# A change to a kernel

A Trainium2 kernel in raw Bass. Each change is traced through the code before it is run; then its result is given, and at the end why.

## The inputs

The reference program's inputs, by name, type and shape:

~~~text
x: float32 [50000, 128]
src: int32 [25000]
dst: int32 [25000]
edge_attr_64: float32 [25000, 64]
edge_weight: float32 [25000]
L0_gnn_W1: float32 [128, 128]
L0_gnn_b1: float32 [128]
L0_gnn_W2: float32 [128, 128]
L0_gnn_b2: float32 [128]
L1_gnn_Wqk: float32 [128, 128]
L1_gnn_bqk: float32 [128]
L1_gnn_Wv: float32 [128, 128]
L1_gnn_bv: float32 [128]
L1_gnn_Wo: float32 [128, 128]
L1_gnn_bo: float32 [128]
L1_gnn_gamma: float32 [128]
L1_gnn_beta: float32 [128]
L2_gnn_We1: float32 [320, 32]
L2_gnn_be1: float32 [32]
L2_gnn_We2: float32 [32, 128]
L2_gnn_be2: float32 [128]
L2_gnn_Wn1: float32 [256, 64]
L2_gnn_bn1: float32 [64]
L2_gnn_Wn2: float32 [64, 128]
L2_gnn_bn2: float32 [128]
L3_gnn_W: float32 [128, 128]
L3_gnn_b: float32 [128]
L3_gnn_gamma: float32 [128]
L3_gnn_beta: float32 [128]
~~~

## The kernel

This version passes the check below. Parts that the changes do not touch are left out, as marked.

~~~python
import math
from contextlib import ExitStack, contextmanager
import concourse.bass as bass
from concourse import mybir
F32 = mybir.dt.float32
BF16 = mybir.dt.bfloat16
F16 = mybir.dt.float16
I32 = mybir.dt.int32
ALU = mybir.AluOpType
ACT = mybir.ActivationFunctionType
AX_X = mybir.AxisListType.X
P = 128
D = 128
N = 50000
E = 25000
HEDGES = 10000
G = 4
NT = 200
# ... lines 19 to 21 left out
NHI, LO_BITS, NLO = 98, 9, 512
NN = NHI * NLO
# ... lines 24 to 30 left out
ZERO = 3200
XC = 2560
# ... lines 33 to 39 stand in the diff
K_LAST = K_EDGE + NT
# ... lines 41 to 49 left out
def pipeline(eng, n, parts, slots=2):
# ... lines 51 to 71 left out
def bounded(eng, count, *parts):
    with eng.Fori(0, count - 1, 2) as i:
        for part in parts:
            part(i, 0)
            part(i + 1, 1)
def bounded_from(eng, first, count, *parts):
    with eng.Fori(first, count - 1, 2) as i:
        for part in parts:
            part(i, 0)
            part(i + 1, 1)
# ... lines 82 to 114 left out
def build(nc, t, debug):
    root = ExitStack()
    with root:
# ... lines 118 to 123 stand in the diff
        sum_d = dram("sum_d", (NGE * P, G * P))
        src_d = dram("src_d", (EP,))
# ... lines 126 to 132 left out
        def sb(name, shape, dt=F32, ctx=root):
            return ctx.enter_context(nc.sbuf_tensor(f"{name}_{stage[0]}", shape, dt))
        def sem(name):
            return nc.alloc_semaphore(f"{name}_{stage[0]}")
# ... lines 137 to 141 left out
        K = sb("K", [P, K_COLS])
        ident = K[:, K_ID:K_ID + P]
        last_row = K[:, K_LAST:K_LAST + 1]
        edge_no = K[:, K_EDGE:K_EDGE + NT]
# ... lines 146 to 150 left out
        dstI = sb("dstI", [P, NT], I32)
# ... lines 152 to 155 left out
        ginv_dst = sb("ginv_dst", [P, NT])
        rg_dst = sb("rg_dst", [P, NT])
# ... lines 158 to 160 left out
        he_last = [sb("he_last0", [P, D]), sb("he_last1", [P, D])]
# ... lines 162 to 166 left out
        W = {n: sb("w_" + n, [P, D]) for n in
             ("W1", "W2", "Wvo", "We1a", "We1b", "We1c", "We2", "Wn1a", "Wn1b", "Wn2", "W3")}
        Wscore = sb("Wscore", [P, D + 1])
        urow = sb("urow", [1, 2 * TW])
        R = {n: sb("r_" + n, [P, D]) for n in ("b1", "b2", "bo", "bvo", "gamma", "beta", "bgamma", "bbeta", "b3")}
        C = {n: sb("c_" + n, [P, 1]) for n in ("be1", "be2", "bn1", "bqk", "bv")}
# ... lines 173 to 175 left out
        bank = [root.enter_context(nc.psum_tensor(f"bank{i}", [P, 512], F32)) for i in range(8)]
        passed = {n: sem("passed_" + n) for n in ("pool", "dve", "act", "pe", "sp")}
        def hold(name, eng, s, value):
            eng.wait_ge(s, value)
            eng.sem_inc(passed[name], 1)
        def rows_of(table, g, width, first=0):
# ... lines 182 to 222 left out
        def gather(pool, out, table, index, s):
            pool.indirect_dma_start(out=out, out_offset=None, in_=table,
                                    in_offset=bass.IndirectOffsetOnAxis(ap=index, axis=0)).then_inc(s, 16)
        def groups_of_low(eng):
            return eng.value_load(low_groups[0:1, 0:1], min_val=4, max_val=NGE)
        def steps_behind(eng):
            return eng.value_load(low_groups[0:1, 1:2], min_val=2, max_val=NH - 20)
        def pre_count(g, s, dmas):
            return (g - s) * (8 * dmas) + 16 * dmas
        with phase() as c:
# ... lines 233 to 235 left out
            rows = sb("rows", [NT // 2, 3, 2, P], I32, c)
            rowsF = sb("rowsF", [NT // 2, 4, 2, P], F32, c)
            wq, wv, wo, wqT, wvT = (sb(f"ld_{n}", [P, D], F32, c) for n in ("q", "v", "o", "qT", "vT"))
            tmpF, nextF = (sb(n, [P, NT], F32, c) for n in ("tmpF", "nextF"))
# ... lines 240 to 242 left out
            before = sb("before", [NT // 2, 2], I32, c)
# ... lines 244 to 248 left out
            deg = {n: sb("deg_" + n, [NHI, NLO], F32, c) for n in ("s", "h", "d")}
            a = {n: sb("a_" + n, [NHI, NLO], F32, c) for n in ("x", "y", "w", "root")}
# ... lines 251 to 258 stand in the diff
            mask = combine = sb("mask", [P, 2, G, G * P], F32, c)
# ... lines 260 to 271 left out
            add = sb("add", [P, 2, G, D], F32, c)
            junk = sb("junk", [P, G * P], F32, c)
            later = sb("later", [P, 3, G], F32, c)
# ... lines 275 to 286 stand in the diff
                    "loads", "zeroed", "zero_ready", "vec", "columns_ps", "columns_in", "weights_ps", "act_link", "rows_out",
                    "x_copied", "hot_ready", "lows_ready", "hot_used", "deg_ready", "root_ready", "totals_ready", "offsets_ps",
                    "meta_ready", "meta_out", "groups_ready", "cols_ready", "cols_ps", "set_up", "firsts_ready"))
            ms_in = [sem(f"ms_in{s}") for s in range(2)]
            q = [{n: sem(f"c{conv}_{n}") for n in (
# ... lines 292 to 295 left out
            er_in, bc_in, sums_out, sums_back, bcd_in, bcs_in = (
                [[sem(f"c{conv}_{n}{s}") for s in range(2)] for conv in range(2)]
                for n in ("er_in", "bc_in", "sums_out", "sums_back", "bcd_in", "bcs_in"))
            group_sums, he_bank, comb_bank, side = [bank[3], bank[4]], [bank[3], bank[4]], [bank[5], bank[6]], bank[7]
# ... lines 300 to 309 left out
            plan = [(wq[:, :], t["L1_gnn_Wqk"]), (wv[:, :], t["L1_gnn_Wv"]), (wo[:, :], t["L1_gnn_Wo"]),
# ... lines 311 to 321 left out
            plan += [(R[dst][:, :], t[n].partition_broadcast(P)) for dst, n in
                     (("b1", "L0_gnn_b1"), ("b2", "L0_gnn_b2"), ("bo", "L1_gnn_bo"), ("gamma", "L1_gnn_gamma"),
# ... lines 324 to 331 stand in the diff
            with nc.Block() as block:
                @block.sync
                def _(sp):
                    for dst, src in first_plan:
                        sp.dma_start(dst, src, allow_slow_non_contiguous=True).then_inc(first_loads, 16)
                    sp.dma_start(K0[:, :], t["consts"][:, K_COLS:K_COLS + Z_COLS]).then_inc(k0_in, 16)
                    for dst, src in plan[10:20]:
                        sp.dma_start(dst, src, allow_slow_non_contiguous=True).then_inc(loads, 16)
# ... lines 340 to 342 left out
                    for dst, src in plan[20:]:
                        sp.dma_start(dst, src, allow_slow_non_contiguous=True).then_inc(loads, 16)
                    sp.wait_ge(groups_ready, 1)
                    n = groups_of_low(sp)
                    sp.wait_ge(set_up, 1)
# ... lines 348 to 352 left out
                    def stages(conv):
# ... lines 354 to 365 left out
                        def load_back(g, s):
# ... lines 367 to 373 left out
                            sp.dma_start(bcs[:, s, :], src_d[bass.ds(g * (G * P), G * P)].partition_broadcast(P)).then_inc(
# ... lines 375 to 386 stand in the diff
                            store_sums(i - 2, 0)
# ... lines 388 to 391 left out
                        store_sums(n - 2, 0)
# ... lines 393 to 409 stand in the diff
                    nc.gpsimd.memset(base[:, :], math.e)
                    nc.gpsimd.memset(eps[:, :], EPS).then_inc(zero_ready, 1)
                    nc.gpsimd.memset(high_rows[:, :, :], 1.0).then_inc(zero_ready, 1)
                    nc.gpsimd.memset(carry[:, :, :, :], 0.0).then_inc(zero_ready, 1)
                    nc.gpsimd.memset(meta[:, :, :], 0.0).then_inc(zero_ready, 1)
                    pool.wait_ge(src_ready, 1)
                    def gathering(conv):
                        e = q[conv]
                        def gathers(g, s):
                            pool.wait_ge(e["h_ready"], g + 1)
                            nc.gpsimd.tensor_copy(ix[:, s, :], srcI[:, bass.ds(g * G, G)]).then_inc(e["ix_ready"], 1)
                            hold("pool", pool, e["ix_ready"], g + 1)
# ... lines 422 to 430 stand in the diff
                    pool.wait_ge(groups_ready, 1)
                    n = groups_of_low(pool)
                    pool.wait_ge(set_up, 1)
# ... lines 434 to 459 left out
                def _(pe):
                    pe.wait_ge(first_loads, 16 * len(first_plan))
# ... lines 462 to 466 left out
                    last.then_inc(columns_ps, 1)
# ... lines 468 to 486 stand in the diff
                    def sources(ready, b, of_low=False):
                        pe.wait_ge(hot_ready, ready)
                        pe.wait_ge(lows_ready, ready)
                        for j in range(G):
                            last = nc.tensor.matmul(bank[0][0:NHI, :], hot[:, b, j, 0:NHI], lows[:, b, j, :], start=False, stop=False,
                                                    skip_group_check=True)
                            if of_low:
                                last = nc.tensor.matmul(bank[1][0:NHI, :], hot[:, b, j, NHI:], lows[:, b, j, :], start=False,
                                                        stop=False, skip_group_check=True)
                        last.then_inc(hot_used, 1)
                    def destinations(ready, b):
                        pe.wait_ge(col_ready, ready)
                        for j in range(G):
                            last = nc.tensor.matmul(bank[2][0:NHI, :], hot[:, b, j, 0:NHI], lows[:, b, j, :], start=False, stop=False,
                                                    skip_group_check=True)
                        last.then_inc(col_used, 1)
                    def stages(conv):
# ... lines 504 to 507 left out
                        def sums(g, s):
# ... lines 509 to 516 left out
                            last.then_inc(e["sums_ps"], 1)
# ... lines 518 to 525 stand in the diff
                        if conv == 0:
                            bounded(pe, n, sums)
                        else:
# ... lines 529 to 534 stand in the diff
                            nc.tensor.matmul(side[:, D:D + 1], edge_cols[:, 1, :], ones[:, 0:1], start=True, stop=True)
                        nc.tensor.matmul(side[:, 0:D], edgesT[:, :, :].rearrange("p b r -> p (b r)"), weight[conv][:, :], start=True,
# ... lines 537 to 551 left out
                        def combined(g, s):
                            pe.wait_ge(e["he_ready"], g + 2)
                            pe.wait_ge(e["combine_ready"], g + 3)
                            pe.wait_ge(e["add_ready"], g + 1)
# ... lines 556 to 558 left out
                                                            he[:, s, k, :], start=k == 0, stop=k == j)
# ... lines 560 to 592 stand in the diff
                                last = nc.tensor.matmul(side[:, 256:256 + D],
# ... lines 594 to 600 stand in the diff
                    stages(0)
                    stages(1)
                @block.scalar
                def _(act):
                    act.preload_act_table(ACT.Sqrt)
                    act.sem_inc(q[0]["h_ready"], 2)
                    act.sem_inc(lows_ready, 3)
# ... lines 608 to 627 stand in the diff
                            last = nc.scalar.activation(lows[:, b, j, :], iota[:, :], ACT.Sign,
                                                        bias=split["ls"][:, bass.ds(at * G + j, 1)])
                        last.then_inc(lows_ready, 1)
                    def stages(conv):
# ... lines 632 to 636 left out
                        act.sem_inc(e["add_ready"], 2)
                        def relus(g, s):
                            if conv == 0:
                                signs(g * 2, 4, g, 5)
                                act.wait_ge(e["mixed"], g + 1)
                                nc.scalar.activation(root[:, s, :], tmp[:, s, 2, :], ACT.Sqrt, bias=eps[:, :],
                                                     scale=1.0 / D).then_inc(e["rooted"], 1)
                            act.wait_ge(e["scaled"], g + 1)
                            act.wait_ge(e["sums_ps"], g + 1)
                            if conv == 0:
                                for j in range(G):
                                    last = nc.scalar.activation(h[:, s, j, :], er[:, s, j, :], ACT.Relu, bias=nb[:, s, j:j + 1],
                                                                scale=rs[:, s, j:j + 1])
# ... lines 650 to 654 left out
                        def sums(g, s):
                            act.wait_ge(e["sums_ps"], g + 3)
                            hold("act", act, sums_out[conv][s], (g - s) * 8 + 16)
                            nc.scalar.activation(edgesT[:, 0, bass.ds(g, 1)], group_sums[s][:, 0:1], ACT.Copy)
# ... lines 659 to 664 stand in the diff
                            for j in range(G):
                                last = nc.scalar.activation(he[:, s, j, :], he_bank[j // 2][:, (j % 2) * TW:(j % 2) * TW + D], ACT.Copy,
                                                            scale=binv[:, s, j:j + 1])
                            last.then_inc(e["he_ready"], 1)
                        def additions(g, s):
                            act.wait_ge(e["comb_ps"], g + 3)
                            hold("act", act, e["landed"], g + 1)
                            if conv == 0:
                                last = nc.scalar.activation(add[:, s, :, :], comb_bank[s][:, :].rearrange("p (j f) -> p j f", j=G),
                                                            ACT.Copy)
                            else:
                                for j in range(G):
                                    last = nc.scalar.activation(add[:, s, j, :], comb_bank[s][:, j * P:(j + 1) * P], ACT.Copy,
# ... lines 678 to 684 stand in the diff
                                signed(g, s, 0)
                            additions(g, s)
# ... lines 687 to 700 stand in the diff
                def _(dve):
                    count = [0]
                    def link(ins):
                        count[0] += 1
                        ins.then_inc(vec, 1)
                        dve.wait_ge(vec, count[0])
# ... lines 707 to 714 left out
                    dve.sem_inc(col_ready, 3)
                    dve.wait_ge(first_loads, 16 * len(first_plan))
                    nc.vector.tensor_copy(rowsF[:, 0:3, :, :], rows[:, :, :, :]).then_inc(columns_in, 1)
                    dve.wait_ge(columns_ps, 1)
                    nc.vector.tensor_copy(srcI[:, :], columns[0]).then_inc(src_ready, 1)
# ... lines 720 to 741 left out
                    def halves(whole, hi, lo):
                        link(nc.vector.tensor_single_scalar(tmpI[:, :], whole[:, :], LO_BITS, ALU.arith_shift_right))
                        link(nc.vector.tensor_copy(split[hi][:, 0:NT], tmpI[:, :]))
                        link(nc.vector.tensor_single_scalar(tmpI[:, :], whole[:, :], NLO - 1, ALU.bitwise_and))
                        link(nc.vector.tensor_copy(split[lo][:, 0:NT], tmpI[:, :]))
# ... lines 747 to 751 left out
                    link(nc.vector.tensor_scalar(cnt[:, :], cnt[:, :], -5.0, float(NH), ALU.mult, ALU.add))
# ... lines 753 to 766 stand in the diff
                        link(nc.vector.tensor_copy(out_row[:, :], nextF[:, :]))
                        link(nc.vector.tensor_scalar(tmpF[:, :], dstF[:, 1:NT + 1], float(N), None, ALU.is_lt))
# ... lines 769 to 773 left out
                    def sources(k, b, at, free, of_low=False):
                        dve.wait_ge(hot_used, k + free)
                        for j in range(G):
                            for part, hi in enumerate(("hs", "hl") if of_low else ("hs",)):
                                last = nc.vector.tensor_scalar(hot[:, b, j, part * NHI:(part + 1) * NHI], iota[:, 0:NHI],
                                                               split[hi][:, bass.ds(at * G + j, 1)], None, ALU.is_equal)
                        last.then_inc(hot_ready, 1)
                    def destinations(k, b, free):
                        dve.wait_ge(col_used, k + free)
                        for j in range(G):
                            at = bass.ds(k * G + j, 1)
# ... lines 785 to 809 stand in the diff
                        dve.wait_ge(root_ready, 1)
                        link(nc.vector.reciprocal(a["root"][:, :], a["root"][:, :]))
                        link(nc.vector.tensor_tensor(a["w"][:, :], a["w"][:, :], a["root"][:, :], ALU.mult))
# ... lines 813 to 825 stand in the diff
                        link(nc.vector.tensor_copy(deg["d"][:, :], bank[2][0:NHI, :]))
                        link(nc.vector.memset(a["y"][:, :], 1.0))
                        link(nc.vector.tensor_tensor_scan(z, a["y"][:, :], deg["d"][:, :], 0.0, ALU.mult, ALU.add))
                        nc.vector.tensor_copy(totals[:, :], z[:, NLO - 1:NLO]).then_inc(totals_ready, 1)
# ... lines 830 to 838 left out
                        link(nc.vector.tensor_scalar(a["x"][:, :], node[:, :], float(N), None, ALU.is_lt))
                        link(nc.vector.tensor_scalar(a["y"][:, :], a["y"][:, :], -1.0, 1.0, ALU.mult, ALU.add))
# ... lines 841 to 847 stand in the diff
                    def stages(conv):
# ... lines 849 to 869 left out
                        def scales(g, s):
                            dve.wait_ge(e["rooted"], g + 1)
                            nc.vector.reciprocal(rs[:, s, :], root[:, s, :]).then_inc(e["inverted"], 1)
                            dve.wait_ge(e["inverted"], g + 1)
# ... lines 874 to 889 stand in the diff
# ... lines 890 to 907 left out
                            if conv == 0:
# ... lines 909 to 925 stand in the diff
# ... lines 926 to 929 left out
                            if conv == 0:
# ... lines 931 to 940 left out
                                nc.vector.tensor_tensor(later[:, 2, :], dump[:, :], now, ALU.subtract).then_inc(e["later_link"], 1)
# ... lines 942 to 958 left out
                        def inverted(g, s):
                            dve.wait_ge(e["he_ps"], g + 3)
                            for b in range(2):
                                last = nc.vector.tensor_tensor(
                                    binv[:, s, 2 * b:2 * b + 2], he_bank[b][:, D:D + TW + 1:TW],
                                    counts[:, bass.ds(g * G + 2 * b, 2)], ALU.add)
                            last.then_inc(e["count_link"], 1)
                            dve.wait_ge(e["count_link"], g + 1)
                            nc.vector.reciprocal(binv[:, s, :], binv[:, s, :]).then_inc(e["binv_ready"], 1)
# ... lines 968 to 977 stand in the diff
                                addressed(g - 1, 1 - s)
                            counted(g, s)
                            inverted(g, s)
# ... lines 981 to 983 left out
# ... lines 984 to 1008 stand in the diff
# ... lines 1009 to 1013 left out
        S = 4
# ... lines 1015 to 1618 left out
        with phase() as c:
# ... lines 1620 to 1622 left out
            B = 2 * G
# ... lines 1624 to 1968 left out
~~~

## The check

Each version is built for the chip and then run in the instruction-level simulator with its race detector on. The run must end, and the outputs must be finite and agree with the reference within bounds. A version can fail by a data race, a semaphore race, a deadlock, NaN or inf, wrong values, a read of memory that it has not written, or a refusal by the build. The simulator fills memory that was never written with NaN and refuses most reads of bytes that still belong to an earlier tile.

## Change 1, to the kernel above

~~~diff
--- before.py
+++ after.py
@@ -33,7 +33,7 @@
 TW = 132
 RW = 260
 EPS = 1e-5
-M_ONE, M_INDEX, M_GINV, M_Q, M_BARE, M_ROOT, M_DINV, M_CHIGH = range(8)
+M_ONE, M_INDEX, M_GINV, M_Q, M_BARE, M_ROOT = range(6)
 V_SUM, V_COUNT = 2 * D, 2 * D + 1
 K_ID = 0
 K_EDGE = K_ID + P
@@ -118,6 +118,7 @@
         def dram(name, shape):
             return nc.dram_tensor(name, shape, F32, kind="ExternalOutput" if debug else "Internal").ap()
         meta_d = dram("meta_d", (NN, 8))
+        dc_d = dram("dc_d", (NN, 2))
         sum1_d = dram("sum1_d", (ZERO * (NGE + 12), D))
         x1_d = dram("x1_d", (2 * XC * (NGE + 6), D))
         n_d = dram("n_d", (NN, XW))
@@ -251,8 +252,8 @@
             a["z"] = sb("a_z", [NHI, NLO + 1], F32, c)
             totals = sb("totals", [NHI, 1], F32, c)
             meta = sb("meta", [NHI, NLO, 8], F32, c)
-            low = sb("low", [P, NT], F32, c)
-            last_low = sb("last_low", [P, NT], F32, c)
+            low = ginv_dst
+            last_low = rg_dst
             bc, bcd, bcs = (sb(n, [P, 2, G * P], F32, c) for n in ("bc", "bcd", "bcs"))
             ix = sb("ix", [P, 2, G], I32, c)
             er, h = (sb(n, [P, 2, G, D], F32, c) for n in ("er", "h"))
@@ -275,12 +276,13 @@
             to = sb("to", [P, 2, G], I32, c)
             to_all = sb("to_all", [P, NT], I32, c)
             dump = sb("dump", [P, G], F32, c)
-            ms = sb("ms", [P, 2, G, 8], F32, c)
+            ms = sb("ms", [P, 2, G, 2], F32, c)
+            dc = sb("dc", [NHI, NLO, 2], F32, c)
             dinv = sb("dinv", [P, NT], F32, c)
             last_cols = sb("last_cols", [P, 2 * G], F32, c)
             weight = [W["W1"], W["W2"]]
-            first_loads, k0_in, src_ready, col_ready, col_used = (sem(n) for n in (
-                "first_loads", "k0_in", "src_ready", "col_ready", "col_used"))
+            first_loads, k0_in, src_ready, col_ready, col_used, low_in, dc_ready, dc_out = (sem(n) for n in (
+                "first_loads", "k0_in", "src_ready", "col_ready", "col_used", "low_in", "dc_ready", "dc_out"))
             loads, zeroed, zero_ready, vec, columns_ps, columns_in, weights_ps, act_link, rows_out, x_copied, \
                 hot_ready, lows_ready, hot_used, deg_ready, root_ready, totals_ready, offsets_ps, meta_ready, meta_out, \
                 groups_ready, cols_ready, cols_ps, set_up, firsts_ready = (sem(n) for n in (
@@ -324,8 +326,10 @@
                       ("beta", "L1_gnn_beta"), ("bgamma", "L3_gnn_gamma"), ("bbeta", "L3_gnn_beta"), ("b3", "L3_gnn_b"))]
             def pieces(ap, rows=4):
                 return ap.rearrange("(a b c) f -> b a (c f)", a=2, c=rows)
-            def clear(eng, first, count, rows=4):
-                eng.dma_start(pieces(sum1_d[bass.ds(first, count), :], rows), pieces(t["x"][N:N + count, :], rows)).then_inc(zeroed, 16)
+            def clear(eng, first, count, rows=5):
+                zeros = meta[0:80, 0:rows * (D // 8), :].rearrange("p l m -> p (l m)")
+                eng.dma_start(sum1_d[bass.ds(first, count), :].rearrange("(p b c) f -> p b (c f)", p=80, c=rows),
+                              zeros.unsqueeze(1).to_broadcast([80, count // (80 * rows), rows * D])).then_inc(zeroed, 16)
             def copy_x(eng, to_first, from_first, count):
                 eng.dma_start(pieces(x1_d[bass.ds(to_first, count), :]), pieces(t["x"][bass.ds(from_first, count), :])).then_inc(
                     x_copied, 16)
@@ -375,12 +379,15 @@
                                 bcs_in[conv][s], 16)
                         def behind(i, b):
                             if conv == 0:
-                                clear(sp, n * ZERO + (i * (ZERO // 5) + 6 * ZERO), ZERO // 5)
+                                clear(sp, n * ZERO + (i * (ZERO // 5) + 6 * ZERO), ZERO // 5, 4)
                             else:
                                 copy_x(sp, n * (2 * XC) + i * (2 * XC // 5), ((n * 5 + i) % NH) * (2 * XC // 5), 2 * XC // 5)
+                        if conv == 0:
+                            sp.wait_ge(zero_ready, 4)
                         load_bc(0, 0)
                         load_bc(1, 1)
                         if conv == 0:
+                            clear(sp, 4 * ZERO, ZERO)
                             clear(sp, 5 * ZERO, ZERO)
                         with sp.Fori(2, n - 1, 2) as i:
                             load_bc(i, 0)
@@ -393,17 +400,22 @@
                         store_sums(n - 1, 1)
                         bounded(sp, m, behind)
                         bounded_from(sp, 2, n, load_back)
-                        sp.wait_ge(meta_ready, conv + 1)
-                        sp.dma_start(meta_d.rearrange("(p l) m -> p (l m)", p=NHI),
-                                     meta[:, :, :].rearrange("p l m -> p (l m)")).then_inc(meta_out, 16)
-                        if conv == 0:
+                        if conv == 1:
+                            sp.wait_ge(meta_ready, 1)
+                            sp.dma_start(meta_d.rearrange("(p l) m -> p (l m)", p=NHI),
+                                         meta[:, :, :].rearrange("p l m -> p (l m)")).then_inc(meta_out, 16)
+                        else:
+                            sp.wait_ge(dc_ready, 1)
+                            sp.dma_start(dc_d.rearrange("(p l) m -> p (l m)", p=NHI),
+                                         dc[:, :, :].rearrange("p l m -> p (l m)")).then_inc(dc_out, 16)
                             sp.wait_ge(firsts_ready, 1)
                             sp.dma_start(first_d.rearrange("(a r p) -> r a p", a=2, p=P), firsts[:, :, :]).then_inc(rows_out, 16)
                     stages(0)
                     stages(1)
                     hold("sp", sp, zeroed, n * 16 + m * 16 + 96)
                     hold("sp", sp, x_copied, n * 16 + m * 16)
-                    sp.wait_ge(meta_out, 32)
+                    sp.wait_ge(meta_out, 16)
+                    sp.wait_ge(dc_out, 16)
                     sp.wait_ge(rows_out, 48)
                 @block.gpsimd
                 def _(pool):
@@ -422,9 +434,9 @@
                             for j in range(G):
                                 gather(pool, er[:, s, j, :], t["x"] if conv == 0 else sum1_d[0:NN + G * P, :], ix[:, s, j:j + 1], er_in[conv][s])
                             if conv == 1:
-                                pool.wait_ge(meta_out, 16)
+                                pool.wait_ge(dc_out, 16)
                                 for j in range(G):
-                                    gather(pool, ms[:, s, j, :], meta_d, ix[:, s, j:j + 1], ms_in[s])
+                                    gather(pool, ms[:, s, j, :], dc_d, ix[:, s, j:j + 1], ms_in[s])
                         return gathers
                     gathering(0)(0, 0)
                     gathering(0)(1, 1)
@@ -468,19 +480,21 @@
                     pe.wait_ge(cols_ready, 1)
                     nc.tensor.matmul(side[:, 300:301], ones, cnt[:, :], start=True, stop=True)
                     nc.tensor.matmul(side[:, 301:302], edge_cols[:, 0, :], ones[:, 0:1], start=True, stop=True).then_inc(cols_ps, 1)
-                    pe.wait_ge(loads, 16 * len(plan))
-                    nc.tensor.transpose(bank[4][:, 0:D], wq[:, :], ident)
-                    nc.tensor.transpose(bank[4][:, D:2 * D], wv[:, :], ident).then_inc(weights_ps, 1)
-                    pe.wait_ge(act_link, 1)
-                    nc.tensor.matmul(bank[5][:, 0:D], wqT[:, :], wqT[:, :], start=True, stop=True)
-                    nc.tensor.matmul(bank[5][:, D:D + 1], wqT[:, :], C["bqk"][:, :], start=True, stop=True)
-                    nc.tensor.matmul(bank[5][0:1, 256:256 + D], C["bqk"][:, :], wqT[:, :], start=True, stop=True)
-                    nc.tensor.matmul(bank[5][0:1, 256 + D:256 + D + 1], C["bqk"][:, :], C["bqk"][:, :], start=True, stop=True)
                     pe.wait_ge(groups_ready, 1)
-                    nc.tensor.matmul(bank[7][:, 0:D], wvT[:, :], wo[:, :], start=True, stop=True)
-                    nc.tensor.matmul(bank[7][:, D:2 * D], C["bv"][:, :].to_broadcast([P, P]), wo[:, :], start=True,
-                                     stop=True).then_inc(weights_ps, 1)
+                    def weight_products():
+                        nc.tensor.transpose(bank[5][:, 0:D], wq[:, :], ident)
+                        nc.tensor.transpose(bank[5][:, D:2 * D], wv[:, :], ident).then_inc(weights_ps, 1)
+                        pe.wait_ge(act_link, 1)
+                        nc.tensor.matmul(bank[6][:, 0:D], wqT[:, :], wqT[:, :], start=True, stop=True)
+                        nc.tensor.matmul(bank[6][:, D:D + 1], wqT[:, :], C["bqk"][:, :], start=True, stop=True)
+                        nc.tensor.matmul(bank[6][0:1, 256:256 + D], C["bqk"][:, :], wqT[:, :], start=True, stop=True)
+                        nc.tensor.matmul(bank[6][0:1, 256 + D:256 + D + 1], C["bqk"][:, :], C["bqk"][:, :], start=True, stop=True)
+                        nc.tensor.matmul(bank[5][:, 0:D], wvT[:, :], wo[:, :], start=True, stop=True)
+                        nc.tensor.matmul(bank[5][:, D:2 * D], C["bv"][:, :].to_broadcast([P, P]), wo[:, :], start=True,
+                                         stop=True).then_inc(weights_ps, 1)
                     n = groups_of_low(pe)
+                    pe.wait_ge(set_up, 1)
+                    m = steps_behind(pe)
                     pe.sem_inc(hot_used, 6)
                     pe.wait_ge(set_up, 1)
                     pe.sem_inc(col_used, 6)
@@ -518,8 +532,8 @@
                             if conv == 0:
                                 sources(g * 2 + 5, 5)
                         def counted_before(g, s):
-                            for k in range(3):
-                                destinations(g * 3 + (k + 1), 3 - s * 3 + k)
+                            for k in range(2):
+                                destinations(g * 2 + (k + 2), 4 - s * 2 + k)
                         def counted_and_sums(g, s):
                             counted_before(g, s)
                             sums(g, s)
@@ -529,6 +543,8 @@
                             sums(0, 0)
                             counted_and_sums(1, 1)
                             bounded_from(pe, 2, n, counted_and_sums)
+                        if conv == 0:
+                            pe.wait_ge(loads, 16 * len(plan))
                         pe.wait_ge(e["sums_in"], n + 2)
                         if conv == 0:
                             pe.wait_ge(cols_ready, 2)
@@ -560,33 +576,30 @@
                             last.then_inc(e["comb_ps"], 1)
                         def counted_first(g, s):
                             if conv == 0:
-                                sources(n * 2 + (g * 3 + 1), 3 - s * 3)
+                                sources(n * 2 + m + (g * 3 + 1), 3 - s * 3)
                             else:
-                                destinations(n * 3 + (g * 2 + 2), 2 - s * 2)
+                                destinations(n * 2 + (g * 3 + 1), 3 - s * 3)
                         def counted_rest(g, s):
-                            if conv == 0:
-                                sources(n * 2 + (g * 3 + 2), 4 - s * 3)
-                                sources(n * 2 + (g * 3 + 3), 5 - s * 3)
-                            else:
-                                destinations(n * 3 + (g * 2 + 3), 3 - s * 2)
+                            for k in range(1, 3):
+                                if conv == 0:
+                                    sources(n * 2 + m + (g * 3 + (k + 1)), 3 - s * 3 + k)
+                                else:
+                                    destinations(n * 2 + (g * 3 + (k + 1)), 3 - s * 3 + k)
                         def slot(g, s):
                             hyperedges(g, s)
                             counted_first(g, s)
                             combined(g, s)
                             counted_rest(g, s)
                         hyperedges(0, 0)
+                        if conv == 0:
+                            bounded(pe, m, lambda i, b: sources(n * 2 + (i + 4), b + 4))
                         combined(0, 0)
                         slot(1, 1)
                         bounded_from(pe, 2, n, slot)
                         counted_first(n, 0)
                         counted_rest(n, 0)
-                        m = steps_behind(pe)
-                        def behind(i, b):
-                            if conv == 0:
-                                sources(n * 5 + (i + 4), b)
-                            else:
-                                destinations(n * 5 + (i + 4), b)
-                        bounded(pe, m, behind)
+                        if conv == 1:
+                            bounded(pe, m, lambda i, b: destinations(n * 5 + (i + 4), b))
                         pe.wait_ge(e["last_cols_ready"], 1)
                         for s in range(2):
                             for k in range(G):
@@ -594,7 +607,10 @@
                                                         last_cols[:, s * G + k:s * G + k + 1].to_broadcast([P, P]), he[:, s, k, :],
                                                         start=s + k == 0, stop=s + k == G)
                         last.then_inc(e["last_ps"], 1)
-                        if conv == 1:
+                        if conv == 0:
+                            pe.wait_ge(e["add_ready"], n + 2)
+                            weight_products()
+                        else:
                             pe.wait_ge(totals_ready, 1)
                             nc.tensor.matmul(bank[0][0:NHI, 0:1], K0[0:NHI, Z_AFTER:Z_AFTER + NHI], totals[:, :], start=True,
                                              stop=True).then_inc(offsets_ps, 1)
@@ -608,20 +624,13 @@
                     for dst, src in plan[0:10]:
                         act.dma_start(dst, src, allow_slow_non_contiguous=True).then_inc(loads, 16)
                     act.wait_ge(first_loads, 16 * len(first_plan))
-                    for k in range(5):
-                        clear(act, k * ZERO, ZERO, 8)
-                    act.wait_ge(weights_ps, 1)
-                    nc.scalar.activation(wqT[:, :], bank[4][:, 0:D], ACT.Copy)
-                    nc.scalar.activation(wvT[:, :], bank[4][:, D:2 * D], ACT.Copy).then_inc(act_link, 1)
-                    act.wait_ge(weights_ps, 2)
-                    nc.scalar.activation(Wscore[:, :], bank[5][:, 0:D + 1], ACT.Copy)
-                    for j in range(2):
-                        nc.scalar.activation(urow[:, j * TW:j * TW + D + 1], bank[5][0:1, 256:256 + D + 1], ACT.Copy)
-                    nc.scalar.activation(W["Wvo"][:, :], bank[7][:, 0:D], ACT.Copy).then_inc(act_link, 1)
-                    act.wait_ge(zero_ready, 1)
+                    act.wait_ge(zero_ready, 4)
+                    for k in range(4):
+                        clear(act, k * ZERO, ZERO)
                     act.wait_ge(groups_ready, 1)
                     n = groups_of_low(act)
                     act.wait_ge(set_up, 1)
+                    m = steps_behind(act)
                     def signs(k, b, at, free):
                         hold("act", act, hot_used, k + free)
                         for j in range(G):
@@ -659,6 +668,8 @@
                             nc.scalar.activation(edgesT[:, 1, bass.ds(g, 1)], group_sums[s][:, G * P - 1:G * P], ACT.Copy)
                             nc.scalar.activation(sumT[:, s, :], group_sums[s][:, :], ACT.Copy).then_inc(e["sums_in"], 1)
                         lagged(act, n, relus, sums)
+                        if conv == 0:
+                            bounded(act, m, lambda i, b: signs(n * 2 + i, b + 4, n * 2 + i, 5))
                         def rows_of_edges(g, s):
                             act.wait_ge(e["binv_ready"], g + 1)
                             act.wait_ge(e["comb_ps"], g + 1)
@@ -678,7 +689,7 @@
                                                                 scale=dinv[:, bass.ds(g * G + j, 1)])
                             last.then_inc(e["add_ready"], 1)
                         def signed(g, s, k):
-                            signs(n * 2 + (g * 3 + k), s * 3 + k, n * 2 + (g * 3 + k), 1)
+                            signs(n * 2 + m + (g * 3 + k), s * 3 + k, n * 2 + m + (g * 3 + k), 1)
                         def slot(g, s):
                             rows_of_edges(g, s)
                             if conv == 0:
@@ -687,14 +698,26 @@
                             if conv == 0:
                                 signed(g, s, 1)
                                 signed(g, s, 2)
-                        bounded(act, n, slot)
+                        rows_of_edges(0, 0)
+                        additions(0, 0)
                         if conv == 0:
-                            m = steps_behind(act)
-                            def behind(i, b):
-                                signs(n * 5 + i, b, n * 5 + i, 5)
-                            bounded(act, m, behind)
+                            for k in range(3):
+                                signed(0, 0, k)
+                        slot(1, 1)
+                        bounded_from(act, 2, n, slot)
+                        if conv == 0:
+                            hold("act", act, hot_used, n * 5 + m + 6)
+                            nc.scalar.activation(a["y"][:, :], bank[1][0:NHI, :], ACT.Copy, scale=0.5).then_inc(low_in, 1)
                             act.wait_ge(deg_ready, 1)
                             nc.scalar.activation(a["root"][:, :], a["w"][:, :], ACT.Sqrt).then_inc(root_ready, 1)
+                            act.wait_ge(weights_ps, 1)
+                            nc.scalar.activation(wqT[:, :], bank[5][:, 0:D], ACT.Copy)
+                            nc.scalar.activation(wvT[:, :], bank[5][:, D:2 * D], ACT.Copy).then_inc(act_link, 1)
+                            act.wait_ge(weights_ps, 2)
+                            nc.scalar.activation(Wscore[:, :], bank[6][:, 0:D + 1], ACT.Copy)
+                            for j in range(2):
+                                nc.scalar.activation(urow[:, j * TW:j * TW + D + 1], bank[6][0:1, 256:256 + D + 1], ACT.Copy)
+                            nc.scalar.activation(W["Wvo"][:, :], bank[5][:, 0:D], ACT.Copy).then_inc(act_link, 1)
                     stages(0)
                     stages(1)
                 @block.vector
@@ -753,14 +776,15 @@
                     link(nc.vector.tensor_scalar(cnt[:, :], cnt[:, :], 2.0, None, ALU.max))
                     link(nc.vector.tensor_copy(low_groups[:, 1:2], cnt[:, :]))
                     dve.sem_inc(set_up, 1)
+                    m = steps_behind(dve)
                     def ends():
-                        link(nc.vector.tensor_scalar(tmpF[:, :], edge_no, float(NN), None, ALU.add))
-                        link(nc.vector.tensor_copy(dump[:, :], tmpF[:, 0:G]))
-                        halves(dstI, "hd", "ld")
                         link(nc.vector.tensor_tensor(seg_end[:, :], dstF[:, 1:NT + 1], nextF[:, :], ALU.not_equal))
                         link(nc.vector.tensor_scalar(last_low[:, :], dstF[:, 1:NT + 1], float(HEDGES - 1), None, ALU.is_equal))
                         link(nc.vector.tensor_tensor(last_low[:, :], last_low[:, :], seg_end[:, :], ALU.mult))
                     def places():
+                        halves(dstI, "hd", "ld")
+                        dve.wait_ge(act_link, 2)
+                        link(nc.vector.tensor_tensor(R["bvo"][:, :], bank[5][:, D:2 * D], R["bo"][:, :], ALU.add))
                         link(nc.vector.tensor_tensor(nextF[:, :], dstF[:, 1:NT + 1], tmpF[:, :], ALU.subtract))
                         link(nc.vector.tensor_tensor(nextF[:, :], nextF[:, :], seg_end[:, :], ALU.mult))
                         link(nc.vector.tensor_tensor(nextF[:, :], nextF[:, :], tmpF[:, :], ALU.add))
@@ -785,25 +809,25 @@
                             nc.vector.tensor_scalar(hot[:, b, j, 0:NHI], iota[:, 0:NHI], split["hd"][:, at], None, ALU.is_equal)
                             last = nc.vector.tensor_scalar(lows[:, b, j, :], iota[:, :], split["ld"][:, at], None, ALU.is_equal)
                         last.then_inc(col_ready, 1)
-                    def of_sources(m):
+                    def of_sources():
                         dve.wait_ge(hot_used, n * 5 + m + 6)
-                        for k, name in ((0, "s"), (1, "h")):
-                            link(nc.vector.tensor_copy(a["z"][:, 1:NLO + 1], bank[k][0:NHI, :]))
-                            link(nc.vector.tensor_scalar(a["z"][:, 0:1], a["z"][:, NLO:NLO + 1], -1.0, None, ALU.mult))
-                            link(nc.vector.tensor_tensor(deg[name][:, :], a["z"][:, 1:NLO + 1], a["z"][:, 0:NLO], ALU.subtract))
-                            link(nc.vector.tensor_scalar(deg[name][:, :], deg[name][:, :], 0.5, None, ALU.mult))
-                            if k == 1:
-                                link(nc.vector.tensor_tensor(deg["h"][:, :], deg["s"][:, :], deg["h"][:, :], ALU.subtract))
-                            else:
-                                nc.vector.tensor_scalar(a["w"][:, :], deg["s"][:, :], 1.0, None, ALU.add).then_inc(deg_ready, 1)
+                        link(nc.vector.tensor_scalar(a["z"][:, 1:NLO + 1], bank[0][0:NHI, :], 0.5, None, ALU.mult))
+                        link(nc.vector.tensor_scalar(a["z"][:, 0:1], a["z"][:, NLO:NLO + 1], -1.0, None, ALU.mult))
+                        link(nc.vector.tensor_tensor(deg["s"][:, :], a["z"][:, 1:NLO + 1], a["z"][:, 0:NLO], ALU.subtract))
+                        dve.wait_ge(low_in, 1)
+                        nc.vector.tensor_tensor(deg["h"][:, 0:1], a["y"][:, 0:1], a["y"][:, NLO - 1:NLO], ALU.add)
+                        link(nc.vector.tensor_tensor(deg["h"][:, 1:NLO], a["y"][:, 1:NLO], a["y"][:, 0:NLO - 1], ALU.subtract))
+                        link(nc.vector.tensor_tensor(deg["h"][:, :], deg["s"][:, :], deg["h"][:, :], ALU.subtract))
                         link(nc.vector.tensor_scalar(a["x"][:, :], deg["s"][:, :], 1.0, None, ALU.max))
                         link(nc.vector.reciprocal(a["x"][:, :], a["x"][:, :]))
                         link(nc.vector.tensor_scalar(a["y"][:, :], deg["s"][:, :], 1.0, None, ALU.min))
                         link(nc.vector.tensor_tensor(a["x"][:, :], a["x"][:, :], a["y"][:, :], ALU.mult))
+                        link(nc.vector.tensor_copy(dc[:, :, 0], a["x"][:, :]))
+                        nc.vector.tensor_tensor(dc[:, :, 1], a["x"][:, :], deg["h"][:, :], ALU.mult).then_inc(dc_ready, 1)
+                        nc.vector.tensor_scalar(a["w"][:, :], deg["s"][:, :], 1.0, None, ALU.add).then_inc(deg_ready, 1)
+                    def of_sources_behind():
                         dve.wait_ge(zero_ready, 4)
-                        link(nc.vector.tensor_copy(meta[:, :, M_DINV], a["x"][:, :]))
-                        nc.vector.tensor_tensor(meta[:, :, M_CHIGH], a["x"][:, :], deg["h"][:, :], ALU.mult).then_inc(meta_ready, 1)
-                    def of_sources_behind():
+                        dve.wait_ge(deg_ready, 1)
                         link(nc.vector.tensor_tensor(high_rows[0:NHI, :, :].rearrange("q j p -> q p j"),
                                                      a["x"][:, :].rearrange("q (p j) -> q p j", j=G),
                                                      deg["h"][:, :].rearrange("q (p j) -> q p j", j=G), ALU.mult))
@@ -813,13 +837,12 @@
                         link(nc.vector.tensor_tensor(a["w"][:, :], a["w"][:, :], a["root"][:, :], ALU.mult))
                         link(nc.vector.tensor_scalar(a["w"][:, :], a["w"][:, :], -0.5, 1.5, ALU.mult, ALU.add))
                         link(nc.vector.tensor_tensor(a["w"][:, :], a["w"][:, :], a["root"][:, :], ALU.mult))
-                        dve.wait_ge(meta_out, 16)
                         link(nc.vector.memset(meta[:, :, M_ONE], 1.0))
                         link(nc.vector.tensor_copy(meta[:, :, M_GINV], a["w"][:, :]))
                         link(nc.vector.scalar_tensor_tensor(out=meta[:, :, M_ROOT], in0=deg["s"][:, :], scalar=1.0, in1=a["w"][:, :],
                                                             op0=ALU.add, op1=ALU.mult))
                         link(nc.vector.tensor_tensor(a["w"][:, :], a["w"][:, :], a["w"][:, :], ALU.mult))
-                    def of_destinations(m):
+                    def of_destinations():
                         node = a["x"]
                         z = a["z"][:, 0:NLO]
                         dve.wait_ge(col_used, n * 5 + m + 6)
@@ -841,7 +864,7 @@
                         link(nc.vector.tensor_tensor(a["x"][:, :], a["x"][:, :], a["y"][:, :], ALU.mult))
                         link(nc.vector.tensor_copy(meta[:, :, M_BARE], a["x"][:, :]))
                         nc.vector.tensor_tensor(meta[:, :, M_Q], a["w"][:, :], a["x"][:, :], ALU.mult).then_inc(meta_ready, 1)
-                        dve.wait_ge(meta_ready, 2)
+                        dve.wait_ge(meta_ready, 1)
                         for k, (one, other) in enumerate(((M_Q, M_Q), (M_Q, M_BARE), (M_Q, M_BARE), (M_BARE, M_BARE))):
                             link(nc.vector.scalar_tensor_tensor(out=a["y"][:, :], in0=meta[:, :, one], scalar=1.0, in1=meta[:, :, other],
                                                                 op0=ALU.mult, op1=ALU.mult, accum_out=node_sums[:, k:k + 1]))
@@ -874,16 +897,16 @@
                             nc.vector.tensor_tensor(nb[:, s, :], neg[:, s, :], rs[:, s, :], ALU.mult).then_inc(e["scaled"], 1)
                         def first_sums(g, s):
                             dve.wait_ge(ms_in[s], pre_count(g, s, G))
-                            nc.vector.tensor_copy(dinv[:, bass.ds(g * G, G)], ms[:, s, :, M_DINV])
+                            nc.vector.tensor_copy(dinv[:, bass.ds(g * G, G)], ms[:, s, :, 0])
                             for j in range(G):
                                 last = nc.vector.scalar_tensor_tensor(
-                                    out=er[:, s, j, :], in0=er[:, s, j, :], scalar=ms[:, s, j, M_DINV:M_DINV + 1],
+                                    out=er[:, s, j, :], in0=er[:, s, j, :], scalar=ms[:, s, j, 0:1],
                                     in1=R["b1"][:, :], op0=ALU.mult, op1=ALU.add)
                             last.then_inc(e["row_link"], 1)
                             dve.wait_ge(e["row_link"], g + 1)
                             for j in range(G):
                                 last = nc.vector.scalar_tensor_tensor(
-                                    out=er[:, s, j, :], in0=he_last[0][:, :], scalar=ms[:, s, j, M_CHIGH:M_CHIGH + 1],
+                                    out=er[:, s, j, :], in0=he_last[0][:, :], scalar=ms[:, s, j, 1:2],
                                     in1=er[:, s, j, :], op0=ALU.mult, op1=ALU.add)
                             last.then_inc(e["scaled"], 1)
                         def masks(g, s):
@@ -909,17 +932,16 @@
                                 dve.wait_ge(e["mask_ready"], g + 3)
                                 nc.vector.tensor_copy(counts[:, bass.ds(g * G, G)], in_group[:, s, :]).then_inc(e["counted"], 1)
                             else:
-                                for k in range(3):
-                                    destinations(g * 3 + k, s * 3 + k, 1)
+                                for k in range(2):
+                                    destinations(g * 2 + k, s * 2 + k + 2, 3)
                         bounded(dve, n, masks)
                         if conv == 0:
                             dve.wait_ge(e["counted"], n)
                             link(nc.vector.tensor_scalar(edge_cols[:, 1, 0:NGE], counts[:, 0:NT:G], first_row, None, ALU.mult))
                             link(nc.vector.tensor_scalar(edge_cols[:, 1, 64:64 + NGE], counts[:, G - 1:NT:G], last_row, None, ALU.mult))
-                            dve.wait_ge(act_link, 2)
-                            link(nc.vector.tensor_tensor(R["bvo"][:, :], side[:, D:2 * D], R["bo"][:, :], ALU.add))
                             dve.sem_inc(cols_ready, 1)
-                            ends()
+                            link(nc.vector.tensor_scalar(tmpF[:, :], edge_no, float(NN), None, ALU.add))
+                            link(nc.vector.tensor_copy(dump[:, :], tmpF[:, 0:G]))
                         def mixing(g, s):
                             dve.wait_ge(bcs_in[conv][s], pre_count(g, s, 1))
                             dve.wait_ge(e["comb_ps"], g + 1)
@@ -968,10 +990,10 @@
                         def counted(g, s):
                             if conv == 0:
                                 for k in range(3):
-                                    sources(n * 2 + (g * 3 + k), s * 3 + k, n * 2 + (g * 3 + k), 1)
+                                    sources(n * 2 + m + (g * 3 + k), s * 3 + k, n * 2 + m + (g * 3 + k), 1)
                             else:
-                                for k in range(2):
-                                    destinations(n * 3 + (g * 2 + k), s * 2 + k, 3)
+                                for k in range(3):
+                                    destinations(n * 2 + (g * 3 + k), s * 3 + k, 1)
                         def slot(g, s):
                             reached(g, s)
                             if conv == 0:
@@ -984,25 +1006,29 @@
                         width = D + 1 if conv == 0 else D
                         nc.vector.tensor_copy(across[:, 0:width], side[:, 0:width]).then_inc(e["across_in"], 1)
                         reached(0, 0)
-                        counted(0, 0)
-                        inverted(0, 0)
+                        if conv == 0:
+                            bounded(dve, m, lambda i, b: sources(n * 2 + i, b + 4, n * 2 + i, 5))
+                            counted(0, 0)
+                            inverted(0, 0)
+                        else:
+                            inverted(0, 0)
+                            counted(0, 0)
                         mixing(1, 1)
                         slot(1, 1)
                         bounded_from(dve, 2, n, lambda g, s: (mixing(g, s), slot(g, s)))
                         if conv == 0:
                             addressed(n - 1, 1)
-                        m = steps_behind(dve)
                         def behind(i, b):
-                            if conv == 0:
-                                sources(n * 5 + i, b, n * 5 + i, 5)
-                            else:
-                                destinations(n * 5 + i, b, 5)
-                        bounded(dve, m, behind)
+                            destinations(n * 5 + i, b, 5)
+                        if conv == 1:
+                            bounded(dve, m, behind)
+                        if conv == 0:
+                            ends()
                         nc.vector.tensor_copy(last_cols[:, :], last_low[:, bass.ds((n - 2) * G, 2 * G)]).then_inc(e["last_cols_ready"], 1)
                         if conv == 0:
-                            of_sources(m)
+                            of_sources()
                         else:
-                            of_destinations(m)
+                            of_destinations()
                         dve.wait_ge(e["last_ps"], 1)
                         nc.vector.tensor_copy(he_last[conv][:, :], side[:, 256:256 + D]).then_inc(e["last_in"], 1)
                         dve.wait_ge(e["last_in"], 1)
~~~

### Trace

1. Hunks in order.
- `M_DINV`, `M_CHIGH` dropped; new DRAM `dc_d` (NN, 2).
- `low`, `last_low` alias `ginv_dst`, `rg_dst`.
- `ms` narrows to 2 columns; new `dc` [98, 512, 2]; new semaphores `low_in`, `dc_ready`, `dc_out`.
- `clear` reads zeros from `meta[0:80]`.
- SP: wait `zero_ready` 4, one more clear, stores `dc` in conv 0 and `meta` in conv 1.
- Pool gathers `ms` from `dc_d` after `dc_out` 16.
- PE: weight products move to the end of conv 0, into banks 5 and 6; the `loads` wait moves; the m extra source steps move forward; destinations run 2 per group, then 3.
- ACT: four clears, m `signs` earlier, copy of bank 1 into `a["y"]`, weight copies at the end.
- DVE: `ends`/`places` re-split, `of_sources` rewritten, `meta_out` wait removed, matching step counts.

2. Clear shapes. With rows=5, `meta[0:80, 0:80, :]` is 640 floats = 5·128, and 3200 // 400 = 8 repeats. With rows=4 it is 512 floats and 640 // 320 = 2. The Trainium skill, DMA: Bandwidth & Descriptors, allows a repeating source and forbids only a repeated destination element; the destination rows are distinct. Fixed clears were 5 + 1 and are now 4 + 2, so the 96 in `n * 16 + m * 16 + 96` still holds.

3. Is `meta` written before the clears read it? The `meta` memset carries the fourth `zero_ready` increment, and `act.wait_ge(zero_ready, 4)` and `sp.wait_ge(zero_ready, 4)` stand ahead of the printed clears.

4. Can DVE overwrite `meta` while a clear still reads it? The `meta_out` wait is gone, and it no longer has a DMA to guard. The first write, `memset(meta[:, :, M_ONE], 1.0)`, follows `dve.wait_ge(root_ready, 1)`. ACT raises `root_ready` after `additions(n-1)`, which holds on `landed` ≥ n with n ≥ 4. The link from `zeroed` to `landed` lies in the Pool lines 434 to 459, which are left out. The printed part of the chain is whole.

5. Source steps, numbered k. `hot_used` starts at 6 and `lows_ready` at 3; the start of `hot_ready` is left out, and PE waits on both with one value. PE step k waits for k+4.
- Extra steps, k = 2n+i, slot b+4, free 5: the writer waits `hot_used` ≥ k+5, so step k−2, the last user of that slot, is done. PE waits `n * 2 + (i + 4)`.
- Group steps, k = 2n+m+3g+k', free 1, so step k−6 is done. With n=10, m=4: group 0 writes slots 0 to 2 at k = 24 to 26. Group 1 writes slot 4 at k=28 and needs step 22, the last extra step on slot 4; slot 5 at k=29 needs step 23.
- PE `counted_first(1, 1)` waits 28, step 24, slot 0. `counted_rest(n, 0)` ends at 5n+m+3 = 57, step 53, slot 5.
The total is 5n+m steps, so `hot_used` reaches n·5+m+6, the value both ACT and DVE wait for.

6. Does the new order form a cycle? ACT's extra `signs` from i=2 need PE's extra sources, which follow `hyperedges(0, 0)`; ACT has finished `lagged` by then, so `sums_in` n+2 is met. DVE runs the extra sources, `counted(0, 0)`, then `inverted(0, 0)`. ACT then does `rows_of_edges(0, 0)`, PE `combined(0, 0)`, ACT `additions(0, 0)` and `signed(0, 0, k)`; PE needs those first in `slot(1, 1)`. The waits inside `hyperedges` and `reached` are left out. The printed waits form a chain.

7. Destination steps. `col_used` starts at 6, `col_ready` at 3.
- Masks stage: k = 2g+k', slots 2 to 5, free 3, so step k−4 is done, the same slot. PE g=1 waits 4, 5 on slots 2, 3; g=2 waits 6, 7 on slots 4, 5.
- Transition with n=10: k=22 writes slot 2 and needs step 16, its last user; k = 23, 24, 25 write slots 3, 4, 5 and need steps 17, 18, 19.
- PE starts at 2n+4 (step 20, slot 0) and ends at 5n+3 (step 49, slot 5); `behind` continues at 5n+4. At k=50 slot 0 was last used by step 44, and the wait covers step 48.
The first conv 1 writes to `hot` and `lows` come after `dve.wait_ge(hot_used, n * 5 + m + 6)`.

8. Banks 5 and 6 are `comb_bank`. `pe.wait_ge(e["add_ready"], n + 2)` puts the transposes after all n additions. ACT copies after `weights_ps` 1; PE rewrites bank 5 after `act_link` 1; ACT reads banks 6 and 5 after `weights_ps` 2; DVE reads `bank[5][:, D:2 * D]` after `act_link` 2. The Trainium skill, PSUM — Partial Sum Buffer, counts even two readers of one bank as a collision, and that last wait separates them. Conv 1's `combined` waits `combine_ready` from DVE. The call of `places` is left out; it also now makes `hd` and `ld`. Every product has `start=True, stop=True`, so no group loses its written-bits. `wq`, `wv`, `wo` are covered by the moved `loads` wait, earlier on PE.

9. End-of-conv-0 order: ACT raises `low_in`, DVE `deg_ready`, ACT `root_ready`, then `act_link` 1 after PE's transposes. PE's `last_cols_ready` is raised before `of_sources`. No wait depends on a later one.

10. `of_sources` values. The old form gave column 0 = 0.5·(v0 + v511) and column l = 0.5·(vl − vl−1). For bank 0 the 0.5 is applied first, which is the same. For bank 1 ACT scales by 0.5, column 0 is `y[0] + y[511]`, the rest are differences; equal again. ACT reads bank 1 while DVE reads bank 0, different banks. DVE touches `a["y"]` only after `low_in`. The unlinked column-0 instruction is followed by a linked one before `deg["h"]` is read whole.

11. `dc` path: column 0 is linked, column 1 raises `dc_ready`, SP waits and stores all 98·512·2 values, Pool waits `dc_out` 16, DVE reads `ms` columns 0 and 1 after `ms_in`. `meta_ready` has one increment and both waits are 1; `meta_out` has one DMA and the wait is 16. Columns 6 and 7 of `meta` hold the memset's zeros.

12. Moved `ends`: `tmpF` and `dump` stay at the old place; `last_low` is written and linked just before `last_cols` reads it, and `nextF` changes only in `places`. Whether `reached` or `addressed` read `seg_end`, and when `ginv_dst` and `rg_dst` are written, is left out. SBUF grows by 4096 − 1600 − 192 = 2304 bytes a partition; the total cannot be formed.

13. Weighing. All traced counts, slots and bank hand-overs agree, and no printed line gives a fault. The riskiest new access is DVE writing `meta` that the clears read; `dve.wait_ge(root_ready, 1)` behind `hold("act", act, e["landed"], g + 1)` closes it as far as printed. The remaining risk is that race, then space at the build. The version should pass.

Verdict before the run: it passes the check (chance of passing: 72 in 100).

### Result

The version passed the check. It also gave the right result on a Trainium2 chip.

## Why change 1 passed

A near version failed with a data race:

~~~text
PsumBankConflict: PSUM bank conflict (core 0): Activation READ(bank5) and the earlier DVE READ(bank5) both use PSUM bank 5, partitions 0-31, and nothing orders them: the earlier instruction is DVE instruction #667 and engine Activation is only synchronized with DVE instructions through #661.
Prior Instruction I-4038 : DVE TensorTensor wait:S[weights_ps_1]>=2 out=[dt.float32@r_bvo_0_set:[[128, 128], [1, 128]]] in=[dt.float32@bank5_set+128:[[512, 128], [1, 128]], dt.float32@r_bo_0_set:[[128, 128], [1, 128]]] op=AluOpType.add  update:S[vec_1]++1
[cut]
~~~

From that version to this one:

~~~diff
--- before.py
+++ after.py
@@ -718,5 +718,5 @@
                             for j in range(2):
                                 nc.scalar.activation(urow[:, j * TW:j * TW + D + 1], bank[6][0:1, 256:256 + D + 1], ACT.Copy)
-                            nc.scalar.activation(W["Wvo"][:, :], bank[5][:, 0:D], ACT.Copy)
+                            nc.scalar.activation(W["Wvo"][:, :], bank[5][:, 0:D], ACT.Copy).then_inc(act_link, 1)
                     stages(0)
                     stages(1)
@@ -784,5 +784,5 @@
                     def places():
                         halves(dstI, "hd", "ld")
-                        dve.wait_ge(weights_ps, 2)
+                        dve.wait_ge(act_link, 2)
                         link(nc.vector.tensor_tensor(R["bvo"][:, :], bank[5][:, D:2 * D], R["bo"][:, :], ALU.add))
                         link(nc.vector.tensor_tensor(nextF[:, :], dstF[:, 1:NT + 1], tmpF[:, :], ALU.subtract))
~~~

The change moves the weight products into banks 5 and 6, and two engines then read bank 5: ACT copies `bank[5][:, 0:D]` into `W["Wvo"]`, and DVE reads `bank[5][:, D:2 * D]` for `R["bvo"]`. The columns are disjoint and both accesses are reads. The Trainium skill, PSUM — Partial Sum Buffer, states that two engines on one bank and quadrant at once collide, reads against reads and disjoint columns included.

The `Wvo` copy carries `.then_inc(act_link, 1)`, the second increment after the one on the `wvT` copy, and `dve.wait_ge(act_link, 2)` stands before DVE's read. The same wait covers PE's writes, since ACT's copy follows `act.wait_ge(weights_ps, 2)`.

In the near version DVE waited on `weights_ps` 2, as ACT does, so both were ordered after PE and neither after the other. The message names the DVE side: I-4038 waits `S[weights_ps_1]>=2`, reads `bank5_set+128` and `r_bo_0_set`, and writes `r_bvo_0_set`. The Activation read is not printed by id; it is likely the `Wvo` copy, ACT's one bank 5 read after that wait in conv 0. Message and skill page agree. The passing kernel above held the same `dve.wait_ge(act_link, 2)` before its read of `side`, bank 7. No run of the near version on a chip is shown.

The trace in hindsight. Step 8 decided it: it named `act_link` 2 as the wait that separates the two readers of bank 5, the wait whose absence the near version's message shows. Step 13 ranked the `meta` clears as the riskiest access instead.

Steps 4, 5, 6, 8 and 12 rested on left-out lines: the link from `zeroed` to `landed`, the start of `hot_ready`, the waits in `hyperedges` and `reached`, the call of `places`, and the writers of `ginv_dst` and `rg_dst`. The pass settles these for the checked run: the build found space, the run ended, and the race detector reported nothing on `meta` or the aliased tiles.

To carry over. When a change makes ScalarE and VectorE read the same PSUM bank and quadrant, check that one reader is ordered after the other's last read of that bank, as here by a wait on an increment attached to it. Both waiting on the matmul's semaphore leaves them unordered, even on disjoint columns.
